# A change to a kernel

A Trainium2 kernel in raw Bass. Each change is traced through the code before it is run; then its result is given, and at the end why.

## The inputs

From the reference program:

~~~python
kernel_name = 'mk_gnn_preln_d4_gnn_r16_37f8c3'
~~~

The reference program's inputs, by name, type and shape:

~~~text
x: float32 [3125, 64]
src: int32 [103125]
dst: int32 [103125]
edge_attr_32: float32 [103125, 32]
edge_attr_64: float32 [103125, 64]
edge_weight: float32 [103125]
edge_weight_n2: float32 [103125]
L0_gnn_W: float32 [64, 64]
L0_gnn_b: float32 [64]
L0_gnn_deg_coeff: float32 [2]
L0_gnn_coeff_param: float32 [3]
L0_gnn_scale_param: float32 [1]
L1_gnn_We: float32 [32, 64]
L1_gnn_be: float32 [64]
L1_gnn_W1: float32 [64, 64]
L1_gnn_b1: float32 [64]
L1_gnn_W2: float32 [64, 64]
L1_gnn_b2: float32 [64]
L1_gnn_eps_gin: float32 []
L1_gnn_gamma: float32 [64]
L1_gnn_beta: float32 [64]
L2_gnn_node_ln_w: float32 [64]
L2_gnn_node_ln_b: float32 [64]
L2_gnn_node_W: float32 [32, 64]
L2_gnn_node_b: float32 [32]
L2_gnn_edge_ln_w: float32 [64]
L2_gnn_edge_ln_b: float32 [64]
L2_gnn_edge_W: float32 [32, 64]
L2_gnn_edge_b: float32 [32]
L2_gnn_red_ln_w: float32 [64]
L2_gnn_red_ln_b: float32 [64]
L2_gnn_red_W: float32 [64, 64]
L2_gnn_red_b: float32 [64]
L3_gnn_W_l: float32 [64, 384]
L3_gnn_W_r: float32 [64, 384]
L3_gnn_att: float32 [6, 64]
L3_gnn_bias: float32 [64]
~~~

## The kernel

This version passes the check below. Parts that the changes do not touch are left out, as marked.

~~~python
import numpy as np
from contextlib import ExitStack, contextmanager
import concourse.bass as bass
from concourse import mybir
F32 = mybir.dt.float32
I32 = mybir.dt.int32
ALU = mybir.AluOpType
ACT = mybir.ActivationFunctionType
AX = mybir.AxisListType.X
DVE = mybir.EngineType.DVE
SP = mybir.EngineType.SP
P = 128
N = 3125
E = 103125
D = 64
# ... lines 16 to 18 left out
TILES = BATCHES * B
PAIRS = BATCHES // 2
NB = -(-(N + P) // P)
NPAD = NB * P
TABLES = B
SROWS = NPAD + P
H = 6
HP = H // 2
# ... lines 27 to 30 left out
class Ctx:
# ... lines 32 to 35 left out
    def sb(self, name, shape, dtype=F32):
        return self.stack.enter_context(self.nc.sbuf_tensor(self.phase + name, shape, dtype))
    def ps(self, name, shape, dtype=F32):
        return self.stack.enter_context(self.nc.psum_tensor(self.phase + name, shape, dtype))
    def sem(self, name):
        self.used.append(self.nc.alloc_semaphore(self.phase + name))
        return self.used[-1]
    def sems(self, *names):
        return [self.sem(n) for n in names]
# ... lines 45 to 54 left out
class Chain:
    def __init__(self, engine, sem):
        self.engine, self.sem, self.count = engine, sem, 0
    def __call__(self, ins):
        self.count += 1
        ins.then_inc(self.sem, 1)
        self.engine.wait_ge(self.sem, self.count)
# ... lines 62 to 71 left out
def wait_past(engine, sem, value):
    if not isinstance(value, int) or value > 0:
        engine.wait_ge(sem, value)
def over(ap, n):
    return ap.unsqueeze(2).to_broadcast([ap.shape[0], ap.shape[1], n])
def rows_over(ap, n):
    return ap.unsqueeze(1).to_broadcast([ap.shape[0], n, ap.shape[1]])
def tiles3(ap, a=B):
# ... lines 80 to 89 stand in the diff
        base_i = c.sb("base_i", [P, TILES], I32)
        za, zb, zc = c.sb("za", [P, TILES]), c.sb("zb", [P, TILES]), c.sb("zc", [P, TILES])
        small = c.sb("small", [P, 16])
# ... lines 93 to 99 stand in the diff
            (k.W0[0:D, :], ins["W0"]), (k.W0[D:D + 1, :], ins["b0"]),
            (k.deg_coeff[:, :], ins["deg_coeff"].partition_broadcast(P)),
            (k.coeff[:, :], ins["coeff_param"].partition_broadcast(P)),
            (k.scale[:, :], ins["scale_param"].partition_broadcast(P)),
            (k.eps_gin[:, :], ins["eps_gin"].partition_broadcast(P)),
            (k.We[:, :], ins["We"]), (k.be[:, :], ins["be"].partition_broadcast(P)),
            (k.W1[:, :], ins["W1"]), (k.b1[:, :], ins["b1"]),
            (k.W2[0:D, :], ins["W2"]), (k.W2[D:D + 1, :], ins["b2"]),
            (k.gamma[:, :], ins["gamma"].partition_broadcast(P)),
            (k.beta[:, :], ins["beta"].partition_broadcast(P)),
            (k.nlw[:, :], ins["nlw"].partition_broadcast(P)),
            (k.nlb[:, :], ins["nlb"].partition_broadcast(P)),
            (k.nW[0:D, :], ins["nWT"]), (k.nW[D:D + 1, :], ins["nb"]),
            (k.elw[:, :], ins["elw"]), (k.elb[:, :], ins["elb"]),
            (k.eW[:, :], ins["eWT"]), (k.eb[:, :], ins["eb"].partition_broadcast(P)),
            (k.rlw[:, :], ins["rlw"]), (k.rlb[:, :], ins["rlb"]),
            (k.rlw_row[:, :], ins["rlw_r"].partition_broadcast(P)),
            (k.rlb_row[:, :], ins["rlb_r"].partition_broadcast(P)),
            (k.rW[0:D, :], ins["rWT"]), (k.rW[D:D + 1, :], ins["rb"]),
            (k.rb[:, :], ins["rb_v"].partition_broadcast(P)),
            (Wlr[0:D, :], ins["Wl"]), (Wlr[D:P, :], ins["Wr"]),
            (att_row[:, :], ins["att_r"].partition_broadcast(P)),
            (k.bias3[:, :], ins["bias"].partition_broadcast(P)),
        ]
        for j in range(HP):
            for o in range(2):
                loads.append((k.Wl_h[o * D:(o + 1) * D, j, :],
                              ins["Wl"][:, (2 * j + o) * D:(2 * j + o + 1) * D]))
# ... lines 128 to 140 stand in the diff
                step = Chain(pool, pool_s)
                exact = dict(allow_small_or_imprecise_dtypes=True)
                pool.iota(k.row0[:, :], pattern=[[1, P]], base=0, channel_multiplier=0, **exact)
                pool.iota(k.row1[:, :], pattern=[[1, P]], base=1, channel_multiplier=0, **exact)
                pool.iota(k.col0[:, :], pattern=[[0, 1]], base=0, channel_multiplier=1, **exact)
                pool.iota(k.col1[:, :], pattern=[[0, 1]], base=1, channel_multiplier=1, **exact)
                step(pool.iota(k.spare_row[:, :], pattern=[[0, 1]], base=NPAD, channel_multiplier=1,
# ... lines 148 to 153 stand in the diff
                act.wait_ge(act_s, 2)
                act.activation(zc[:, :], zb[:, :], ACT.Exp, scale=-1.0).then_inc(act_s, 1)
                act.activation(small[:, 2:3], small[:, 1:2], ACT.Exp, scale=-1.0).then_inc(act_s, 1)
                act.activation(k.coeff_e[:, :], k.coeff_d[:, :], ACT.Exp).then_inc(act_s, 1)
                act.wait_ge(act_s, 5)
                act.activation(zb[:, :], zc[:, :], ACT.Ln, bias=1.0).then_inc(soft_ready, 1)
                act.activation(small[:, 3:4], small[:, 2:3], ACT.Ln, bias=1.0).then_inc(soft_ready, 1)
# ... lines 161 to 167 stand in the diff
                dve.memset(k.zero_o2[:, :], 0)
                dve.memset(k.hT[D:D + 1, :], 1.0)
                step(dve.memset(k.coeff_s[:, :], 0.0))
                dve.wait_ge(loaded, 16 * len(loads))
                dve.wait_ge(pool_s, 1)
# ... lines 173 to 179 left out
                step(dve.tensor_tensor(k.ident[:, :], k.row0[:, :],
                                       k.col0[:, :].to_broadcast([P, P]), ALU.is_equal))
                step(dve.tensor_scalar(k.center[:, :], k.ident[0:D, 0:D], -1.0 / D, None, ALU.add))
# ... lines 183 to 186 left out
                dve.tensor_scalar(za[:, :], w2[:, :], k.deg_coeff[:, 0:1], k.deg_coeff[:, 1:2],
                                  ALU.mult, ALU.add).then_inc(z_ready, 1)
                step(dve.tensor_tensor(dst_f[:, :], k.src_f[:, :], dst_f[:, :], ALU.not_equal))
                step(dve.tensor_tensor(w1[:, :], w1[:, :], dst_f[:, :], ALU.mult))
                dve.wait_ge(soft_ready, 2)
# ... lines 192 to 214 left out
        with nc.psum_tensor("fold", [P, 512], F32) as fold, nc.Block() as block:
            @block.tensor
            def _(pe):
                pe.matmul(fold[0:D, 0:HALF], k.center[:, :], k.eWw[:, :], start=True, stop=True)
                pe.matmul(fold[0:D, 64:64 + D], k.center[:, :], k.rWw[:, :], start=True, stop=True)
                pe.matmul(fold[:, 128:128 + HALF], k.elb_col[:, :], k.eW[:, :],
                          start=True, stop=True)
                pe.matmul(fold[:, 192:192 + D], k.rlb_col[:, :], k.rW[0:D, :],
                          start=True, stop=True).then_inc(done, 1)
            @block.vector
            def _(dve):
                dve.wait_ge(done, 1)
                dve.tensor_copy(k.eR[:, 0:HALF], fold[0:D, 0:HALF])
                dve.tensor_copy(k.eR[:, HALF:HALF + D], k.center[:, :])
                dve.tensor_copy(k.rR[:, 0:D], fold[0:D, 64:64 + D])
# ... lines 230 to 235 stand in the diff
        self.var_ready, self.std_ready = c.sems("variance_ready", "std_ready")
        self.stat = c.sb("stat", [P, 4, NB])
        self.n_dve = self.n_act = 0
# ... lines 239 to 254 left out
def transposed(pe, k, ps, src, rows=P):
    for b in range(NB):
        last = pe.transpose(ps[0:D, b * P:(b + 1) * P], src[:, b, :], k.ident[:, :])
    return last
def node0(nc, k):
    with Ctx(nc, "node0_") as c:
        step_s, h_ready, hT_ready, hTs_ready, wh_ready, nsq_ready, nrm_ready, row_ready, stored = c.sems(
            "dve_step", "h_ready", "hT_in_psum", "hT_ready", "wh_in_psum", "norm_square_ready",
            "norm_ready", "rows_ready", "table_stored")
        norm = Norm(c, k)
        nsq = c.sb("nsq", [P, NB])
        ps = c.ps("node_ps", [P, 4096])
        with nc.Block() as block:
            @block.scalar
            def _(act):
                norm.act(act)
                act.wait_ge(nsq_ready, 1)
                act.activation(k.wh[:, :, D], nsq[:, :], ACT.Sqrt).then_inc(nrm_ready, 1)
            @block.vector
            def _(dve):
                step = Chain(dve, step_s)
                norm.dve(dve, step, k.h[:, :, :], k.x[:, :, :], k.t1[:, :, :])
                dve.tensor_scalar(k.h[:, :, :], k.h[:, :, :], 0.0, None, ALU.max).then_inc(h_ready, 1)
                dve.wait_ge(hT_ready, 1)
                dve.tensor_copy(k.hT[0:D, :], ps[0:D, 0:NPAD]).then_inc(hTs_ready, 1)
                dve.wait_ge(wh_ready, 1)
                step(dve.tensor_copy(k.wh[:, :, 0:D], tiles3(ps[:, 0:NB * D], NB)))
                step(dve.tensor_tensor(k.t1[:, :, :], k.wh[:, :, 0:D], k.wh[:, :, 0:D], ALU.mult))
                dve.tensor_reduce(nsq[:, :], k.t1[:, :, :], AX, ALU.add).then_inc(nsq_ready, 1)
            @block.tensor
            def _(pe):
                pe.wait_ge(h_ready, 1)
                transposed(pe, k, ps, k.h).then_inc(hT_ready, 1)
                pe.wait_ge(hTs_ready, 1)
                for b in range(NB):
                    last = pe.matmul(ps[:, b * D:(b + 1) * D], k.hT[:, b * P:(b + 1) * P],
                                     k.W0[:, :], start=True, stop=True)
                last.then_inc(wh_ready, 1)
# ... lines 293 to 300 stand in the diff
        got = [c.sem(f"partial_loaded{i}") for i in range(TABLES)]
        norm = Norm(c, k)
        part = [c.sb(f"partial{i}", [P, NB, D]) for i in range(4)]
        with nc.Block() as block:
            @block.sync
            def _(sp):
                for i in range(TABLES):
# ... lines 308 to 317 stand in the diff
                norm.act(act)
            @block.vector
            def _(dve):
                step = Chain(dve, step_s)
                step(dve.tensor_scalar(k.t1[:, :, :], k.wh[:, :, 0:D], k.coeff_s[:, 2:3], None, ALU.mult))
                for i in range(TABLES):
                    dve.wait_ge(got[i], 16)
                    step(dve.tensor_tensor(k.t1[:, :, :], k.t1[:, :, :], part[i % 4][:, :, :], ALU.add))
                step(dve.tensor_tensor(k.x[:, :, :], k.x[:, :, :], k.t1[:, :, :], ALU.add))
                norm.dve(dve, step, k.h[:, :, :], k.x[:, :, :], k.t1[:, :, :])
                step(dve.tensor_scalar(k.h[:, :, :], k.h[:, :, :], 0.0, None, ALU.max))
                dve.tensor_tensor(k.t1[:, :, :], k.h[:, :, :], rows_over(k.be[:, :], NB),
                                  ALU.add).then_inc(hb_ready, 1)
                for acc in k.acc:
                    dve.memset(acc, 0.0)
def node2(nc, k):
    with Ctx(nc, "node2_") as c:
        (step_s, hT_ready, gin_ready, m1_ready, r_ready, m2_ready, h_ready, zT_ready, zTs_ready,
         n_ready, l_ready, lT_ready, lTs_ready, e_ready, hn_ready, stored) = c.sems(
            "dve_step", "hT_in_psum", "gin_ready", "mlp1_in_psum", "mlp1_ready", "mlp2_in_psum",
# ... lines 338 to 340 left out
        ps = c.ps("node_ps", [P, 4096])
        chunks = [(o, min(512, NPAD - o)) for o in range(0, NPAD, 512)]
        with nc.Block() as block:
            @block.tensor
            def _(pe):
# ... lines 346 to 352 stand in the diff
                for b in range(NB):
                    last = pe.matmul(ps[:, b * D:(b + 1) * D], k.hT[:, b * P:(b + 1) * P],
                                     k.W2[:, :], start=True, stop=True)
# ... lines 356 to 359 left out
                for b in range(NB):
# ... lines 361 to 366 left out
                for b in range(NB):
                    last = pe.matmul(ps[:, b * D:(b + 1) * D], k.hT[:, b * P:(b + 1) * P],
                                     k.rW[:, :], start=True, stop=True)
                last.then_inc(e_ready, 1)
            @block.scalar
            def _(act):
                act.wait_ge(m1_ready, 1)
                act.activation(k.hT[0:D, :], ps[0:D, 0:NPAD], ACT.Relu, bias=k.b1[:, :]).then_inc(r_ready, 1)
                for _ in range(4):
                    norm.act(act)
            @block.vector
            def _(dve):
                step = Chain(dve, step_s)
# ... lines 380 to 387 stand in the diff
                step(dve.scalar_tensor_tensor(k.t1[:, :, :], k.t1[:, :, :], 0.2, k.t1[:, :, :],
                                              ALU.mult, ALU.max))
                norm.dve(dve, step, k.t2[:, :, :], k.t1[:, :, :], k.h[:, :, :])
                step(dve.tensor_tensor(k.t2[:, :, :], k.t2[:, :, :], rows_over(k.gamma[:, :], NB), ALU.mult))
                step(dve.tensor_tensor(k.t2[:, :, :], k.t2[:, :, :], rows_over(k.beta[:, :], NB), ALU.add))
                step(dve.tensor_tensor(k.x[:, :, :], k.x[:, :, :], k.t2[:, :, :], ALU.add))
                norm.dve(dve, step, k.h[:, :, :], k.x[:, :, :], k.t1[:, :, :])
                step(dve.tensor_scalar(k.h[:, :, :], k.h[:, :, :], 0.0, None, ALU.max))
                norm.dve(dve, step, k.t2[:, :, :], k.h[:, :, :], k.t1[:, :, :])
                step(dve.tensor_tensor(k.t2[:, :, :], k.t2[:, :, :], rows_over(k.nlw[:, :], NB), ALU.mult))
                dve.tensor_tensor(k.t2[:, :, :], k.t2[:, :, :], rows_over(k.nlb[:, :], NB),
                                  ALU.add).then_inc(h_ready, 1)
                dve.wait_ge(zT_ready, 1)
                dve.tensor_copy(k.hT[0:D, :], ps[0:D, 0:NPAD]).then_inc(zTs_ready, 1)
                dve.wait_ge(n_ready, 1)
                step(dve.memset(k.wh[:, :, HALF:D], 0.0))
                step(dve.tensor_copy(k.wh[:, :, 0:HALF], m2[:, :, 0:HALF]))
                dve.scalar_tensor_tensor(k.wh[:, :, 0:HALF], k.wh[:, :, 0:HALF], 0.01,
                                         k.wh[:, :, 0:HALF], ALU.mult, ALU.max).then_inc(hn_ready, 1)
                dve.wait_ge(hn_ready, 1)
                norm.dve(dve, step, k.t2[:, :, :], k.wh[:, :, 0:D], k.t1[:, :, :])
                step(dve.tensor_tensor(k.t2[:, :, :], k.t2[:, :, :], rows_over(k.rlw_row[:, :], NB), ALU.mult))
                dve.tensor_tensor(k.t2[:, :, :], k.t2[:, :, :], rows_over(k.rlb_row[:, :], NB),
                                  ALU.add).then_inc(l_ready, 1)
                dve.wait_ge(lT_ready, 1)
                dve.tensor_copy(k.hT[0:D, :], ps[0:D, 0:NPAD]).then_inc(lTs_ready, 1)
                for acc in k.acc:
                    dve.memset(acc, 0.0)
                dve.wait_ge(e_ready, 1)
                step(dve.tensor_copy(k.t1[:, :, :], m2))
                step(dve.scalar_tensor_tensor(k.local[:, :, :], k.t1[:, :, :], 0.01, k.t1[:, :, :],
                                              ALU.mult, ALU.max))
# ... lines 420 to 426 stand in the diff
    with Ctx(nc, "node3_") as c:
        step_s, a_ready, h_ready, stored = c.sems("dve_step", "sums_in_psum", "h_ready", "table_stored")
        norm = Norm(c, k)
        deg = c.sb("deg", [P, 2, NB])
        ps = c.ps("node_ps", [P, 8, 512])
        PER = 7
        with nc.Block() as block:
            @block.tensor
            def _(pe):
# ... lines 436 to 442 stand in the diff
            def _(act):
                norm.act(act)
            @block.vector
            def _(dve):
                step = Chain(dve, step_s)
                step(dve.tensor_tensor(k.acc[0], k.acc[0], k.acc[1], ALU.add))
                dve.wait_ge(a_ready, 1)
                for g in range(-(-NB // PER)):
                    b0, b1 = g * PER, min(NB, (g + 1) * PER)
                    v = tiles3(ps[:, g, 0:(b1 - b0) * (D + 1)], b1 - b0)
                    step(dve.tensor_tensor(k.t1[:, b0:b1, :], v[:, :, 0:D], k.local[:, b0:b1, :], ALU.add))
                    step(dve.tensor_scalar(deg[:, 0, b0:b1], v[:, :, D], 1.0, None, ALU.add))
                step(dve.reciprocal(deg[:, 1, :], deg[:, 0, :]))
                step(dve.tensor_tensor(k.t1[:, :, :], k.t1[:, :, :], over(deg[:, 1, :], D), ALU.mult))
                step(dve.tensor_tensor(k.x[:, :, :], k.x[:, :, :], k.t1[:, :, :], ALU.add))
                norm.dve(dve, step, k.h[:, :, :], k.x[:, :, :], k.t1[:, :, :])
                dve.tensor_scalar(k.h[:, :, :], k.h[:, :, :], 0.0, None, ALU.max).then_inc(h_ready, 1)
# ... lines 460 to 492 stand in the diff
                dve.tensor_scalar(k.h[:, :, :], k.t1[:, :, :], 0.0, None, ALU.min).then_inc(m_ready, 1)
                step(dve.tensor_scalar(k.t1[:, :, :], k.t1[:, :, :], 0.0, L, ALU.max, ALU.mult))
                step(dve.tensor_tensor(k.x[:, :, :], k.x[:, :, :], k.t1[:, :, :], ALU.add))
                dve.wait_ge(e_ready, 1)
                step(dve.tensor_scalar(k.t2[:, :, :], k.t2[:, :, :], -1.0, L * A, ALU.add, ALU.mult))
# ... lines 498 to 508 stand in the diff
        self.k, self.table, self.slot, self.free = k, table, slot, free
        self.idx = [c.sb(f"gather_idx{h}", [P, B], I32) for h in (0, 1)]
        self.gate = c.sem("pool_gate")
        self.idx_loaded = [c.sem(f"idx_loaded{h}") for h in (0, 1)]
        self.gathered = [c.sem(f"gathered{h}") for h in (0, 1)]
# ... lines 514 to 535 left out
def window_starts(nc, k, engine, t, h):
    return nc.values_load_multi_w_load_instructions(
        k.dst_i[0:1, bass.ds(t * 2 * B + h * B, B)], [engine], min_val=0, max_val=N,
        skip_runtime_bounds_check_because="dst is a node's number, 0 to N - 1, or N in the padding")[1]
# ... lines 540 to 542 left out
def edge0(nc, k):
    with Ctx(nc, "edge0_") as c:
# ... lines 545 to 558 left out
        rows_ready = [c.sem(f"rows_loaded{h}") for h in (0, 1)]
        win_ready = [c.sem(f"window_loaded{h}") for h in (0, 1)]
        scattered = [c.sem(f"scattered{h}") for h in (0, 1)]
        (oht_ready, same_ready, vw_ready, wc_ready, dup_ready, val_ready, sidx_ready, gate2) = c.sems(
            "onehot_ready", "same_ready", "weighted_ready", "dst_rows_in_psum", "sums_in_psum",
            "sums_ready", "scatter_idx_ready", "pool_gate2")
        (rank_done, last_done, stands_done, moved_done, prod_done, norms_done, dot_done, floor_done,
         recip_done, sim_done, parts_done, signed_done, weight_done) = c.sems(
# ... lines 567 to 569 left out
        ga = Gather(c, k, k.t_wh, lambda h, j: g[h][:, j, :], norms_done)
        with nc.Block() as block:
# ... lines 572 to 632 left out
            def _(act):
                act.sem_inc(val_ready, 2)
                def body(t, last):
                    for h in (0, 1):
                        n = 2 * t + h + 1
                        act.wait_ge(dup_ready, n + 2)
                        wait_past(act, scattered[h], B * 16 * t)
                        act.activation(val[h][:, :, :], dup[h][:, :, :], ACT.Copy).then_inc(val_ready, 1)
                pairs(act, body)
# ... lines 642 to 696 left out
def accumulate(nc, dve, k, ps, rows, t, h, n, added):
    for j, base in enumerate(window_starts(nc, k, DVE, t, h)):
        dve.wait_ge(added[j - 2], n if j != 1 else n + 1)
        acc = k.acc[j % 2][0:rows, bass.ds(base, P)]
        dve.tensor_tensor(acc, acc, ps[0:rows, j, :], ALU.add).then_inc(added[j], 1)
def edge1(nc, k):
    with Ctx(nc, "edge1_") as c:
# ... lines 704 to 709 left out
        ea_ready = [c.sem(f"edge_attr_loaded{h}") for h in (0, 1)]
        oh_ready, m_ready, msg_ready, sums_ready = c.sems(
            "onehot_ready", "msg_in_psum", "msg_ready", "sums_in_psum")
        ga = Gather(c, k, k.t_h, lambda h, j: g[h][:, j, :], m_ready)
        added = [c.sem(f"added{j}") for j in range(B)]
        with nc.Block() as block:
            @block.sync
            def _(sp):
                def body(t, last):
                    for h in (0, 1):
                        ga.load(sp, t, h)
                        sp.wait_ge(m_ready, 2 * t + h + 1)
                        sp.dma_start(ea[h][:, :], k.ea32[bass.ds(2 * t + h, 1)].rearrange("a f e -> (a f) e")
                                     ).then_inc(ea_ready[h], 16)
                pairs(sp, body)
            @block.gpsimd
            def _(pool):
                ga.loop(nc, pool)
            @block.tensor
            def _(pe):
                def messages(n, h, tt):
# ... lines 731 to 737 left out
                    mm.then_inc(m_ready, 1)
                pe.sem_inc(sums_ready, 2)
                pe.sem_inc(m_ready, 2)
# ... lines 741 to 755 left out
            def _(act):
                act.sem_inc(msg_ready, 2)
                def body(t, last):
                    for h in (0, 1):
                        n = 2 * t + h + 1
                        act.wait_ge(m_ready, n + 2)
                        act.wait_ge(sums_ready, n)
                        act.activation(msg[h][:, :, :], m[h][:, :, :], ACT.Relu).then_inc(msg_ready, 1)
                pairs(act, body)
            @block.vector
            def _(dve):
                dve.sem_inc(added[B - 2], 1)
                dve.sem_inc(added[B - 1], 2)
                onehot(dve, k, oh[0][:, :, :], 0, 0).then_inc(oh_ready, 1)
                def body(t, last):
                    for h in (0, 1):
                        n = 2 * t + h + 1
                        if not (last and h):
                            onehot(dve, k, oh[1 - h][:, :, :], t + h, 1 - h).then_inc(oh_ready, 1)
                        dve.wait_ge(sums_ready, n + 2)
                        accumulate(nc, dve, k, sp_[h], D, t, h, n, added)
                pairs(dve, body)
def edge2(nc, k):
    with Ctx(nc, "edge2_") as c:
# ... lines 780 to 793 left out
        ea_ready = [c.sem(f"edge_attr_loaded{h}") for h in (0, 1)]
        (hep_ready, sq1, std1_ready, inv1, he_sc, he_b, cat_ready, catTp_ready, catT_ready, rp_ready,
         sq2, std2_ready, inv2, u_sc, u_b, oh_ready, msg_ready, sums_ready, ones_ready) = c.sems(
# ... lines 797 to 801 left out
        added = [c.sem(f"added{j}") for j in range(B)]
        with nc.Block() as block:
            @block.sync
            def _(sp):
                def body(t, last):
                    for h in (0, 1):
                        ga.load(sp, t, h)
                        wait_past(sp, hep_ready, 2 * t + h - 1)
                        sp.dma_start(ea[h][:, :], k.ea64[bass.ds(2 * t + h, 1)].rearrange("a f e -> (a f) e")
                                     ).then_inc(ea_ready[h], 16)
                pairs(sp, body)
            @block.gpsimd
            def _(pool):
                ga.loop(nc, pool)
# ... lines 816 to 861 left out
            def _(act):
                def root(ps, q, n, sq, ready):
# ... lines 864 to 868 left out
                    act.activation(st[:, 3 * q + 1, :], st[:, 3 * q, :], ACT.Sqrt, bias=k.eps[:, :],
                                   scale=1.0 / D).then_inc(ready, 1)
                act.wait_ge(hep_ready, 1)
                root(hep[:, :, HALF:HALF + D], 0, 1, sq1, std1_ready)
                def body(t, first, last):
                    for h in (0, 1):
                        n = 2 * t + h + 1
                        act.wait_ge(catTp_ready, n + 2)
                        act.activation(catT[:, :], catTp[:, :], ACT.Copy).then_inc(catT_ready, 1)
# ... lines 878 to 931 left out
def edge3a(nc, k):
    with Ctx(nc, "edge3a_") as c:
# ... lines 934 to 944 left out
        rows_ready = [c.sem(f"rows_loaded{h}") for h in (0, 1)]
        win_ready = [c.sem(f"window_loaded{h}") for h in (0, 1)]
        kept = [c.sem(f"rows_kept{h}") for h in (0, 1)]
        stored = [c.sem(f"scores_stored{h}") for h in (0, 1)]
        oht_ready, hcTp_ready, hcT_ready, z_ready, terms_ready, summed, scTp_ready, scT_ready = c.sems(
# ... lines 950 to 952 left out
        with nc.Block() as block:
# ... lines 954 to 981 left out
            def _(pool):
                ga.loop(nc, pool, kept)
            @block.tensor
            def _(pe):
                pe.sem_inc(hcTp_ready, 2)
                pe.sem_inc(z_ready, 8)
# ... lines 988 to 1000 left out
                def project(n, h, q):
# ... lines 1002 to 1006 left out
                    mm.then_inc(z_ready, 1)
# ... lines 1008 to 1028 left out
            def _(act):
                act.sem_inc(hcT_ready, 1)
                act.sem_inc(scT_ready, 1)
                def turned(n, h):
                    act.wait_ge(hcTp_ready, n + 2)
                    act.wait_ge(z_ready, 4 * n)
                    act.activation(hcT[h][:, :], hcTp[:, :], ACT.Copy).then_inc(hcT_ready, 1)
                def store(n, h, at, tt):
                    act.wait_ge(scTp_ready, n + 2)
                    wait_past(act, stored[h], 16 * tt)
                    act.activation(scT[h][:, :], scTp[:, :], ACT.Copy).then_inc(scT_ready, 1)
                    act.wait_ge(scT_ready, n + 1)
                    act.dma_start(k.scores_d[:, bass.ds(at, 1)].rearrange("h a b e -> h (a b) e"),
                                  scT[h][:, :]).then_inc(stored[h], 16)
# ... lines 1043 to 1056 left out
                for h in (0, 1):
                    act.wait_ge(stored[h], 16 * PAIRS)
            @block.vector
            def _(dve):
# ... lines 1061 to 1069 left out
                def weigh(n, q):
                    dve.wait_ge(z_ready, 4 * (n - 1) + q + 9)
# ... lines 1072 to 1075 left out
                def sum_terms(n, h, half):
                    dve.wait_ge(terms_ready, 4 * (n - 1) + 2 * half + 4)
# ... lines 1078 to 1096 left out
def softmax(nc, k):
    Q = P
    sc = k.accT[0:Q, 0:H * TILES].rearrange("p (h e) -> p h e", h=H)
    with Ctx(nc, "softmax_") as c:
# ... lines 1101 to 1105 left out
        src = c.sb("src", [Q, TILES], I32)
# ... lines 1107 to 1112 left out
        loaded, step_s, edge_ready, edgeT_ready, carryT_ready, carry_ready, m_ready, p_ready, a_ready, stored = c.sems(
            "loaded", "dve_step", "edge_ready", "edge_t_ready", "carry_t_ready", "carry_ready",
            "shifted_ready", "exp_ready", "alpha_ready", "alpha_stored")
        ps = c.ps("carry_ps", [P, 512])
        with nc.Block() as block:
            @block.sync
            def _(sp):
                runs = k.scores_d.rearrange("h n b e -> h (n b e)").rearrange("h (q e) -> q h e", q=Q)
                sp.dma_start(sc, runs).then_inc(loaded, 16)
                sp.dma_start(ids[:, 0:TILES], k.dst_seq[0:Q * TILES].rearrange("(q e) -> q e", q=Q)
                             ).then_inc(loaded, 16)
                sp.dma_start(ids[:, TILES:TILES + 2],
                             k.dst_seq[TILES:TILES + Q * TILES].rearrange("(q e) -> q e", q=Q)[:, 0:2]
                             ).then_inc(loaded, 16)
                sp.dma_start(src[:, :], k.src_run[:, :]).then_inc(loaded, 16)
                sp.wait_ge(a_ready, 1)
                sp.dma_start(runs, mx[:, :, :]).then_inc(stored, 16)
                sp.wait_ge(stored, 16)
            @block.tensor
            def _(pe):
                for i, (a, o) in enumerate([(1, 0), (H, 0), (H, 2), (H, 0), (H, 2)]):
                    pe.wait_ge(edge_ready, i + 1)
                    pe.transpose(ps[0:a, 0:Q], edge[:, 0, 0:a], k.ident[0:Q, 0:Q])
                    pe.transpose(ps[0:a, P:P + Q], edge[:, 1, 0:a], k.ident[0:Q, 0:Q]
                                 ).then_inc(edgeT_ready, 1)
                    pe.wait_ge(carryT_ready, i + 1)
                    pe.transpose(ps[0:Q, 256:256 + a], carryT[0:a, o:o + Q], k.ident[0:a, 0:a]
                                 ).then_inc(carry_ready, 1)
            @block.scalar
            def _(act):
                act.wait_ge(m_ready, 1)
                act.activation(sc, mx[:, :, :], ACT.Exp).then_inc(p_ready, 1)
            @block.vector
            def _(dve):
# ... lines 1147 to 1169 left out
                dve.wait_ge(loaded, 64)
# ... lines 1171 to 1182 left out
                dve.tensor_tensor(mx[:, :, :], sc, mx[:, :, :], ALU.subtract).then_inc(m_ready, 1)
# ... lines 1184 to 1190 left out
def edge3b(nc, k):
    POOL_T, ACT_T = range(0, 5), range(5, 8)
    with Ctx(nc, "edge3b_") as c:
# ... lines 1194 to 1200 left out
        raw_ready = [c.sem(f"alpha_loaded{h}") for h in (0, 1)]
        st_ready = [c.sem(f"rows_loaded{h}") for h in (0, 1)]
        alp_ready, al_ready, hp_pool, hp_act, oh_ready, zeroed = c.sems(
            "alpha_in_psum", "alpha_ready", "weighted_by_gpsimd",
            "weighted_by_scalar", "onehot_ready", "second_accumulator_zeroed")
        summed = [c.sem(f"sums_in_psum{j}") for j in range(B)]
        added = [c.sem(f"added{j}") for j in range(B)]
# ... lines 1208 to 1213 left out
        with nc.Block() as block:
            @block.sync
            def _(sp):
                def body(t, last):
                    for h in (0, 1):
                        n = 2 * t + h + 1
                        at = bass.ds(2 * t + h, 1)
                        sp.wait_ge(alp_ready, n)
                        sp.dma_start(raw[h][:, :], k.scores_d[:, at].rearrange("h a b e -> h (a b) e")
                                     ).then_inc(raw_ready[h], 16)
                        for used in (hp_pool, hp_act):
                            sp.wait_ge(used, n)
                        sp.dma_start(st[h][:, :, :], k.kept[at].rearrange("a p (b d) -> (a p) b d", b=B)
                                     ).then_inc(st_ready[h], 16)
                pairs(sp, body)
            @block.gpsimd
            def _(pool):
                nc.gpsimd.memset(k.accT2[:, :], 0.0).then_inc(zeroed, 1)
                pool.sem_inc(hp_pool, 2)
                def body(t, last):
                    for h in (0, 1):
                        n = 2 * t + h + 1
                        pool.wait_ge(st_ready[h], 16 * (t + 1))
                        pool.wait_ge(summed[B - 1], n)
                        pool.wait_ge(al_ready, n)
                        weigh(nc.gpsimd, h, POOL_T).then_inc(hp_pool, 1)
                pairs(pool, body)
# ... lines 1241 to 1283 left out
            def _(dve):
# ... lines 1285 to 1297 left out
                def body(t, last):
                    for h in (0, 1):
# ... lines 1300 to 1302 left out
                        for j, base in enumerate(window_starts(nc, k, DVE, t, h)):
                            dve.wait_ge(summed[j], n + 2 if j == B - 1 else n)
                            dve.wait_ge(added[j - 2], n + starts[j - 2] - (j < 2))
                            acc = acc3[j % 2][:, :, bass.ds(base, P)]
                            dve.tensor_tensor(acc, acc, sums[j % 4][:, :, :], ALU.add).then_inc(added[j], 1)
                pairs(dve, body)
def build(nc, ins, out, stop=99):
    k = Kept()
    dram = lambda name, shape: nc.dram_tensor(name, shape, F32).ap()
    k.t_wh = dram("table_wh", (NPAD, WH))
    k.t_h = dram("table_h", (NPAD, D))
    k.t_hn = dram("table_hn", (NPAD, HALF))
    k.t_h3 = dram("table_h3", (NPAD, D))
    k.kept = dram("kept_rows", (BATCHES, P, B * D))
    k.scores_d = dram("scores_by_head", (H, BATCHES, B, P))
    k.scatter_sums = [dram(f"scatter_sums{i}", (SROWS, D)) for i in range(TABLES)]
    k.src_run = ins["src_run"]
    k.src_t, k.dst_row, k.src_row, k.ea32, k.ea64, k.dst_seq = (
        ins["src_t"], ins["dst_row"], ins["src_row"], ins["ea32"], ins["ea64"], ins["dst_seq"])
    with Ctx(nc) as c:
        k.x = c.sb("x", [P, NB, D])
        k.h = c.sb("h", [P, NB, D])
        k.t1 = c.sb("t1", [P, NB, D])
        k.wh = c.sb("wh", [P, NB, WH])
        k.local = c.sb("local", [P, NB, D])
        k.accT = c.sb("accT", [P, HP * NPAD])
# ... lines 1329 to 1335 left out
        k.ident = c.sb("ident", [P, P])
# ... lines 1337 to 1354 left out
        k.eps1 = c.sb("eps1", [P, 1])
        k.We = c.sb("We", [32, D])
        k.be = c.sb("be", [P, D])
        k.W1 = c.sb("W1", [D, D])
# ... lines 1359 to 1378 left out
        k.Wl_h = c.sb("Wl_h", [P, HP, D])
        k.eWw = c.sb("eWw", [D, HALF])
        k.rWw = c.sb("rWw", [D, D])
        k.eR = c.sb("eR", [D, HALF + D])
        k.rR = c.sb("rR", [D, 2 * D])
        k.ec = c.sb("ec", [P, HALF])
# ... lines 1385 to 1390 stand in the diff
        setup(nc, k, ins)
        node0(nc, k)
        edge0(nc, k)
# ... lines 1394 to 1400 left out
        if stop > 3:
            edge3a(nc, k)
            softmax(nc, k)
            with Ctx(nc, "layer3_") as layer:
                k.accT2 = layer.sb("accT2", [P, HP * NPAD])
                edge3b(nc, k)
                node4(nc, k, out)
def kernel(x, src, dst, edge_attr_32, edge_attr_64, edge_weight, edge_weight_n2, L0_gnn_W, L0_gnn_b,
# ... lines 1409 to 1415 left out
    def padded(a, rows, fill=0):
        a = np.asarray(a)
        out = np.full((rows,) + a.shape[1:], fill, a.dtype)
# ... lines 1419 to 1431 left out
    seq = np.full((BATCHES + 1) * ROWS, -2, np.int32)
    seq[0] = -1
    seq[1:1 + BATCHES * ROWS] = padded(dst, TILES * P, N)
    arrays = {
        "x": padded(x, NPAD),
        "src_t": by_tile(src), "dst_t": by_tile(dst, N),
        "src_row": padded(src, TILES * P).reshape(BATCHES, ROWS),
        "src_run": padded(src, TILES * P).reshape(P, TILES),
        "dst_row": padded(dst, TILES * P, N).reshape(BATCHES, ROWS), "dst_seq": seq,
# ... lines 1441 to 1444 left out
        "We": L1_gnn_We, "be": vec(L1_gnn_be), "W1": L1_gnn_W1, "b1": col(L1_gnn_b1),
# ... lines 1446 to 1458 left out
    ins = {name[3:]: nc.dram_tensor(name, a.shape, mybir.dt.from_np(a.dtype), kind="ExternalInput").ap()
           for name, a in arrays.items()}
    out = nc.dram_tensor("out", (N, D), F32, kind="ExternalOutput").ap()
    build(nc, ins, out)
    return _run(nc, [arrays], core_ids=[0]).results[0]["out"]
~~~

## The check

Each version is built for the chip and then run in the instruction-level simulator with its race detector on. The run must end, and the outputs must be finite and agree with the reference within bounds. A version can fail by a data race, a semaphore race, a deadlock, NaN or inf, wrong values, a read of memory that it has not written, or a refusal by the build. The simulator fills memory that was never written with NaN and refuses most reads of bytes that still belong to an earlier tile.

## Change 1, to the kernel above

~~~diff
--- before.py
+++ after.py
@@ -80,10 +80,10 @@
     return ap.rearrange("p (a b) -> p a b", a=a)
 def setup(nc, k, ins):
     with Ctx(nc, "setup_") as c:
-        loaded, chain_s, pool_s, act_s, cleared, zero_ready, z_ready, soft_ready, done = c.sems(
-            "params_loaded", "dve_step", "pool_step", "act_step", "tables_cleared", "zeros_ready",
+        loaded, chain_s, pool_s, act_s, zero_ready, z_ready, soft_ready, done = c.sems(
+            "params_loaded", "dve_step", "pool_step", "act_step", "zeros_ready",
             "softplus_arg_ready", "softplus_parts_ready", "spare")
-        zeros = c.sb("zeros", [P, SROWS // P * D])
+        zeros = k.accT[:, 0:SROWS // P * D]
         w2 = c.sb("deg_v", [P, TILES])
         w1 = c.sb("adj_v", [P, TILES])
         dst_f = c.sb("dst_f", [P, TILES])
@@ -93,7 +93,7 @@
         Wlr, att_row, tmp = c.sb("Wlr", [P, H * D]), c.sb("att_row", [P, H * D]), c.sb("tmp", [P, H * D])
         Watt = c.sb("Watt", [P, H])
         loads = [
-            (k.x[:, :, :], ins["x"].rearrange("(b p) d -> p b d", p=P)),
+            (k.x[:, :, :], ins["x"].rearrange("(p b) d -> p b d", p=P)),
             (k.src_i[:, :], ins["src_t"]), (k.dst_i[:, :], ins["dst_t"]),
             (w1[:, :], ins["w_t"]), (w2[:, :], ins["w2_t"]),
             (base_i[:, :], ins["dst_t"][0:1, :].to_broadcast([P, TILES])),
@@ -128,13 +128,12 @@
         with nc.Block() as block:
             @block.sync
             def _(sp):
-                for dst, src in loads:
+                for dst, src in loads[0::2]:
                     sp.dma_start(dst, src).then_inc(loaded, 16)
                 sp.wait_ge(zero_ready, 1)
                 for i in range(TABLES):
                     sp.dma_start(k.scatter_sums[i].rearrange("(p r) d -> p (r d)", p=P),
-                                 zeros[:, :]).then_inc(cleared, 16)
-                sp.wait_ge(cleared, 16 * TABLES)
+                                 zeros).then_inc(k.tables_cleared, 16)
                 sp.wait_ge(loaded, 16 * len(loads))
             @block.gpsimd
             def _(pool):
@@ -148,6 +147,8 @@
                                **exact))
             @block.scalar
             def _(act):
+                for dst, src in loads[1::2]:
+                    act.dma_start(dst, src).then_inc(loaded, 16)
                 act.wait_ge(z_ready, 1)
                 act.activation(zb[:, :], za[:, :], ACT.Abs).then_inc(act_s, 1)
                 act.activation(small[:, 1:2], small[:, 0:1], ACT.Abs).then_inc(act_s, 1)
@@ -161,7 +162,7 @@
             @block.vector
             def _(dve):
                 step = Chain(dve, chain_s)
-                dve.memset(zeros[:, :], 0.0).then_inc(zero_ready, 1)
+                dve.memset(zeros, 0.0).then_inc(zero_ready, 1)
                 dve.memset(k.eps[:, :], 1e-5)
                 dve.memset(k.zero_i[:, :], 0)
                 dve.memset(k.zero_o[:, :], 0)
@@ -230,6 +231,8 @@
                 dve.tensor_copy(k.rR[:, D:2 * D], k.center[:, :])
                 dve.tensor_tensor(k.ec[:, :], fold[:, 128:128 + HALF], k.eb[:, :], ALU.add)
                 dve.tensor_tensor(k.rc[:, :], fold[:, 192:192 + D], k.rb[:, :], ALU.add)
+def block_columns(ap, b):
+    return ap.rearrange("p (q b) -> p b q", b=NB)[:, b, :]
 class Norm:
     def __init__(self, c, k):
         self.k = k
@@ -293,8 +296,9 @@
             @block.sync
             def _(sp):
                 sp.wait_ge(nrm_ready, 1)
-                sp.dma_start(k.t_wh.rearrange("(b p) d -> p b d", p=P), k.wh[:, :, :]).then_inc(stored, 16)
+                sp.dma_start(k.t_wh.rearrange("(p b) d -> p b d", p=P), k.wh[:, :, :]).then_inc(stored, 16)
                 sp.wait_ge(stored, 16)
+                sp.wait_ge(k.tables_cleared, 16 * TABLES)
 def node1(nc, k):
     with Ctx(nc, "node1_") as c:
         step_s, hb_ready, stored = c.sems("dve_step", "hb_ready", "table_stored")
@@ -308,10 +312,10 @@
                     if i >= 4:
                         sp.wait_ge(step_s, i - 2)
                     sp.dma_start(part[i % 4][:, :, :],
-                                 k.scatter_sums[i][0:NPAD, :].rearrange("(b p) d -> p b d", p=P)
+                                 k.scatter_sums[i][0:NPAD, :].rearrange("(p b) d -> p b d", p=P)
                                  ).then_inc(got[i], 16)
                 sp.wait_ge(hb_ready, 1)
-                sp.dma_start(k.t_h.rearrange("(b p) d -> p b d", p=P), k.t1[:, :, :]).then_inc(stored, 16)
+                sp.dma_start(k.t_h.rearrange("(p b) d -> p b d", p=P), k.t1[:, :, :]).then_inc(stored, 16)
                 sp.wait_ge(stored, 16)
             @block.scalar
             def _(act):
@@ -346,7 +350,7 @@
                 transposed(pe, k, ps, k.h).then_inc(hT_ready, 1)
                 pe.wait_ge(gin_ready, 1)
                 for o, w in chunks:
-                    last = pe.matmul(ps[0:D, o:o + w], k.W1[:, :], k.accT[0:D, o:o + w],
+                    last = pe.matmul(ps[0:D, o:o + w], k.W1[:, :], k.acc[1][0:D, o:o + w],
                                      start=True, stop=True)
                 last.then_inc(m1_ready, 1)
                 pe.wait_ge(r_ready, 1)
@@ -380,8 +384,10 @@
                 step(dve.tensor_scalar(k.eps1[:, :], k.eps_gin[:, :], 1.0, None, ALU.add))
                 step(dve.tensor_tensor(k.acc[0][0:D, :], k.acc[0][0:D, :], k.acc[1][0:D, :], ALU.add))
                 dve.wait_ge(hT_ready, 1)
-                dve.scalar_tensor_tensor(k.accT[0:D, 0:NPAD], ps[0:D, 0:NPAD], k.eps1[0:D, :],
-                                         k.accT[0:D, 0:NPAD], ALU.mult, ALU.add).then_inc(gin_ready, 1)
+                dve.scalar_tensor_tensor(k.acc[1][0:D, :].rearrange("p (b q) -> p b q", b=NB),
+                                         ps[0:D, 0:NPAD].rearrange("p (b q) -> p b q", b=NB), k.eps1[0:D, :],
+                                         k.acc[0][0:D, :].rearrange("p (q b) -> p b q", b=NB),
+                                         ALU.mult, ALU.add).then_inc(gin_ready, 1)
                 dve.wait_ge(m2_ready, 1)
                 m2 = tiles3(ps[:, 0:NB * D], NB)
                 step(dve.tensor_copy(k.t1[:, :, :], m2))
@@ -420,7 +426,7 @@
             @block.sync
             def _(sp):
                 sp.wait_ge(hn_ready, 1)
-                sp.dma_start(k.t_hn.rearrange("(b p) d -> p b d", p=P),
+                sp.dma_start(k.t_hn.rearrange("(p b) d -> p b d", p=P),
                              k.wh[:, :, 0:HALF]).then_inc(stored, 16)
                 sp.wait_ge(stored, 16)
 def node3(nc, k):
@@ -436,7 +442,7 @@
                 pe.wait_ge(step_s, 1)
                 for b in range(NB):
                     o = b % PER * (D + 1)
-                    last = pe.matmul(ps[:, b // PER, o:o + D + 1], k.accT[0:D + 1, b * P:(b + 1) * P],
+                    last = pe.matmul(ps[:, b // PER, o:o + D + 1], block_columns(k.acc[0], b),
                                      k.ident[0:D + 1, 0:D + 1], start=True, stop=True)
                 last.then_inc(a_ready, 1)
             @block.scalar
@@ -460,33 +466,51 @@
             @block.sync
             def _(sp):
                 sp.wait_ge(h_ready, 1)
-                sp.dma_start(k.t_h3.rearrange("(b p) d -> p b d", p=P), k.h[:, :, :]).then_inc(stored, 16)
+                sp.dma_start(k.t_h3.rearrange("(p b) d -> p b d", p=P), k.h[:, :, :]).then_inc(stored, 16)
                 sp.wait_ge(stored, 16)
 def node4(nc, k, out):
     L = 1.0507009873554805
     A = 1.6732632423543772
     with Ctx(nc, "node4_") as c:
-        step_s, o_ready, m_ready, e_ready, x_ready, stored = c.sems(
-            "dve_step", "heads_in_psum", "negative_part_ready", "exp_ready", "x_ready", "out_stored")
-        ps = c.ps("node_ps", [P, 2048])
+        step_s, one_summed, two_summed, oT_ready, copied, o_ready, m_ready, e_ready, x_ready, stored = c.sems(
+            "dve_step", "summed_by_gpsimd", "summed_by_vector", "heads_t_in_psum", "heads_t_ready", "heads_in_psum", "negative_part_ready", "exp_ready", "x_ready", "out_stored")
+        ps = c.ps("node_ps", [P, 4096])
+        oT = k.accT2[0:D, 0:NPAD]
+        def part(acc, j):
+            return acc[:, j * NPAD:(j + 1) * NPAD]
         with nc.Block() as block:
+            @block.gpsimd
+            def _(pool):
+                nc.gpsimd.tensor_tensor(part(k.accT, 1), part(k.accT, 1), part(k.accT2, 1),
+                                        ALU.add).then_inc(one_summed, 1)
             @block.tensor
             def _(pe):
+                for i, (j, ready, count) in enumerate([(0, two_summed, 1), (2, two_summed, 2), (1, one_summed, 1)]):
+                    pe.wait_ge(ready, count)
+                    for o in range(0, NPAD, 512):
+                        w = min(512, NPAD - o)
+                        last = pe.matmul(ps[0:D, o:o + w], k.Wl_h[:, j, :], part(k.accT, j)[:, o:o + w],
+                                         start=(i == 0), stop=(i == HP - 1))
+                last.then_inc(oT_ready, 1)
+                pe.wait_ge(copied, 2)
                 for b in range(NB):
-                    for j in range(HP):
-                        for acc in (k.accT, k.accT2):
-                            last = pe.matmul(ps[:, b * D:(b + 1) * D],
-                                             acc[:, j * NPAD + b * P:j * NPAD + (b + 1) * P],
-                                             k.Wl_h[:, j, :], start=(j == 0 and acc is k.accT),
-                                             stop=(j == HP - 1 and acc is k.accT2))
+                    last = pe.matmul(ps[:, b * D:(b + 1) * D], block_columns(oT, b), k.ident[0:D, 0:D],
+                                     start=True, stop=True)
                 last.then_inc(o_ready, 1)
             @block.scalar
             def _(act):
+                act.wait_ge(oT_ready, 1)
+                act.activation(oT[:, 0:NPAD // 2], ps[0:D, 0:NPAD // 2], ACT.Copy).then_inc(copied, 1)
                 act.wait_ge(m_ready, 1)
                 act.activation(k.t2[:, :, :], k.h[:, :, :], ACT.Exp).then_inc(e_ready, 1)
             @block.vector
             def _(dve):
                 step = Chain(dve, step_s)
+                for j in (0, 2):
+                    dve.tensor_tensor(part(k.accT, j), part(k.accT, j), part(k.accT2, j),
+                                      ALU.add).then_inc(two_summed, 1)
+                dve.wait_ge(oT_ready, 1)
+                dve.tensor_copy(oT[:, NPAD // 2:NPAD], ps[0:D, NPAD // 2:NPAD]).then_inc(copied, 1)
                 dve.wait_ge(o_ready, 1)
                 step(dve.tensor_tensor(k.t1[:, :, :], tiles3(ps[:, 0:NB * D], NB),
                                        rows_over(k.bias3[:, :], NB), ALU.add))
@@ -498,11 +522,12 @@
                 dve.tensor_tensor(k.x[:, :, :], k.x[:, :, :], k.t2[:, :, :], ALU.add).then_inc(x_ready, 1)
             @block.sync
             def _(sp):
-                full = N // P
+                full = N // NB
                 sp.wait_ge(x_ready, 1)
-                sp.dma_start(out[0:full * P, :].rearrange("(b p) d -> p b d", p=P),
-                             k.x[:, 0:full, :]).then_inc(stored, 16)
-                sp.dma_start(out[full * P:N, :], k.x[0:N - full * P, full, :]).then_inc(stored, 16)
+                sp.dma_start(out[0:full * NB, :].rearrange("(p b) d -> p b d", b=NB),
+                             k.x[0:full, :, :]).then_inc(stored, 16)
+                sp.dma_start(out[full * NB:N, :].rearrange("(p b) d -> p b d", p=1),
+                             k.x[full:full + 1, 0:N - full * NB, :]).then_inc(stored, 16)
                 sp.wait_ge(stored, 32)
 class Gather:
     def __init__(self, c, k, table, slot, free):
@@ -1385,6 +1410,7 @@
         k.rc = c.sb("rc", [P, D])
         k.elb_col = c.sb("elb_col", [D, P])
         k.rlb_col = c.sb("rlb_col", [D, P])
+        k.tables_cleared = c.sem("tables_cleared")
         k.hT = k.accT[0:D + 1, NPAD:2 * NPAD]
         k.acc = [k.accT[0:D + 1, 0:NPAD], k.accT[0:D + 1, 2 * NPAD:3 * NPAD]]
         k.t2 = k.accT[:, 2 * NPAD:2 * NPAD + NB * D].rearrange("p (b d) -> p b d", b=NB)
~~~

### Trace

1. Hunks in order.
   - setup: `cleared` is dropped, `zeros` becomes `k.accT[:, 0:SROWS // P * D]`, and `x` is loaded as `"(p b) d"`.
   - setup: loads are split over sync and scalar. The table clears increment `k.tables_cleared`, with no wait in setup.
   - `block_columns` is new.
   - node0: the store layout changes, and `sp.wait_ge(k.tables_cleared, 16 * TABLES)` is added.
   - node1: partial loads and the `t_h` store change layout.
   - node2: the gin result goes to `k.acc[1]` through permuted views, the W1 matmul reads it, and the `t_hn` store changes.
   - node3: `lhsT` is strided, and the `t_h3` store changes.
   - node4: GpSimd and Vector sum the accumulators, PSUM grows to 4096 columns, and there is a transposed product, two copies, a second matmul and a new output split.
   - build: `k.tables_cleared` is allocated.

2. Sizes. `NB = ceil(3253/128) = 26`, `NPAD = 3328`, `SROWS = 3456`, and 3456/128·64 = 1728. `zeros` is accT columns 0 to 1727. `hT` starts at 3328 and `t2` at 6656, so neither overlaps. `scatter_sums[i]` as `"(p r) d -> p (r d)"` is [128, 1728], the same shape.

3. Can anything overwrite `zeros` while the clears still read it? The printed setup and node0 lines write `hT` in accT and nothing in columns 0 to 1727. The memset precedes the DMAs through `zero_ready`. The first later users of the tables and of `k.acc` are in edge0 and node1, after node0's block. Sync waits there for all eight or so clears, 16 each, before the block ends. The semaphore belongs to the outer `Ctx`, so setup's exit does not take it. Setup lines 173-179 and 192-214 are left out.

4. Split loads: both queues increment `loaded`. Vector and sync each wait for `16 * len(loads)`, the full total over both slices, so no partial count is accepted. Scalar's first compute waits for `z_ready`, which Vector gives after its own `loaded` wait. Plain DMAs from the scalar queue are legal.

5. Layout: x[p, b] is node 26p+b. Each table store with `"(p b) d"` puts that at row 26p+b, so gathers and windows by node number still hit. The scatter tables are indexed by node, and node1 reads them the same way. The printed partition-block stores are all changed: t_wh, t_h, t_hn, t_h3 and out.

6. node2: `transposed` writes PSUM column 128b+q from h[q, b], node 26q+b. The accumulator has column n for node n. View `"p (q b) -> p b q"` reads column 26q+b at position (b, q). The PSUM and output views `"p (b q) -> p b q"` use 128b+q. For b=1, q=2 this is column 130 against accumulator column 53 = 26·2+1; for b=25, q=127 both give 3327. All agree. One input is in PSUM and one in SBUF, each starting at partition 0, which is legal.

7. Output `k.acc[1]`: its old contents were consumed by the preceding `step(...)` add. It overlaps `t2` (columns 6656 to 8319). The first `t2` write is in a norm after `m2_ready`. PE issues those W2 matmuls after the W1 matmuls that read `k.acc[1]`, and matmuls complete in program order. The overlap closes on `dve.wait_ge(m2_ready, 1)`. The W1 output keeps order 128b+q, so relu into hT and the W2 slices give node 26q+b on partition q.

8. node3: `block_columns(k.acc[0], b)` is [65, 128] with step 26, starting at b; the last column for b=25 is 3327. As `lhsT` against a 65-wide identity it gives [128, 65]. PE waits `step_s` 1 for the accumulator sum. Partition q, block b matches `k.local`. The step is along the free dimension, so it only affects speed.

9. node4 sums: part j is columns 3328j to 3328j+3327. Vector handles 0 and 2, GpSimd handles 1, and both are SBUF only. PE takes j=0 at `two_summed` 1, j=2 at 2, and j=1 at `one_summed` 1. Each semaphore has one incrementing engine. Sum then multiply by `Wl_h` equals the old six-term product.

10. PSUM groups: chunks 0, 512, ... 3072 (the last 256 wide) take banks 0 to 6. Each bank has a single group, with start at i=0 and stop at i=2. Seven open groups in different banks do not clear one another. 4096 columns are 16 KiB, exactly eight banks; edge3b's context has exited by then.

11. `oT` is accT2[0:64, 0:3328]. Vector's read of accT2 part 0 finished before `two_summed` 1, which PE awaited before reaching `oT_ready`, so Scalar's overwrite is ordered. GpSimd's part 1 starts at column 3328 and is also finished. `t2` overlaps accT part 2, but `ACT.Exp` waits `m_ready`, which follows `o_ready`.

12. The two copies: Scalar reads PSUM columns 0 to 1663 and Vector reads 1664 to 3327, both released by `oT_ready`. 1664/512 = 3.25, so bank 3 (1536 to 2047) is read by both, in quadrants 0 and 1, and nothing orders them. The Trainium skill's PSUM page counts read against read by two engines on one bank and quadrant as a collision when simultaneous. In time, Vector starts in bank 3 and needs 384 columns, about 400 ns at 0.96 GHz plus the fixed part. Scalar reaches column 1536 only after about 1280 ns at 0.833 ns each. Started together they do not meet. No bytes are shared and neither writes PSUM, so this is a hazard only if the check treats a shared bank as a conflict between reads. It remains the one open point.

13. After the copies: PE waits `copied` 2, one increment from each engine, so the full total is needed. It then overwrites banks 0 to 3 (26·64 = 1664 columns, eight blocks per bank, none crossing a bank). Each block is a complete start/stop group. `block_columns(oT, b)` picks 26q+b, so partition q holds the right node.

14. Output: full = 3125//26 = 120, giving 3120 rows from x[0:120]. The remaining 5 rows are x[120:121, 0:5], nodes 3120 to 3124. There are two DMAs and a wait for 32.

15. Weighing: the permutation is consistent at every printed place, the waits count out, and lifetimes in accT close. The riskiest new access is the shared bank 3 between the Scalar and Vector reads, disjoint in bytes and separated in time by the traversal order. PE's reuse of those banks is closed by `pe.wait_ge(copied, 2)`. The forecast is a pass, with a bank conflict as the main alternative.

Verdict before the run: it passes the check (chance of passing: 76 in 100).

### Result

The version failed with a data race.

~~~text
PsumBankConflict: PSUM bank conflict (core 0): Activation READ(node4_node_ps) and the earlier DVE READ(node4_node_ps) both use PSUM bank 3, partitions 0-31, and nothing orders them: the earlier instruction is DVE instruction #6481 and engine Activation is only synchronized with DVE instructions through #6480.
Prior Instruction I-7036 : DVE TensorCopy wait:S[node4_heads_t_in_psum]>=1 out=[dt.float32@layer3_accT2_set+1664:[[9984, 64], [1, 1664]]] in=[dt.float32@node4_node_ps_set+1664:[[4096, 64], [1, 1664]]]  update:S[node4_heads_t_ready]++1
Current Instruction I-7028 : ACT Activation wait:S[node4_heads_t_in_psum]>=1 out=[dt.float32@layer3_accT2_set:[[9984, 64], [1, 1664]]] in=[dt.float32@node4_node_ps_set:[[4096, 64], [1, 1664]], 0, 1, 0] func=ActivationFunctionType.Copy  update:S[node4_heads_t_ready]++1
~~~

## Trying a fix

Step 12 found this fault: the Activation read #I-7028 covers columns 0 to 1663 and the DVE read #I-7036 starts at 1664, so both use bank 3. Both wait only for `heads_t_in_psum`. Splitting at column 1536, a bank boundary, separates them.

~~~diff
--- before.py
+++ after.py
@@ -501,5 +501,5 @@
             def _(act):
                 act.wait_ge(oT_ready, 1)
-                act.activation(oT[:, 0:NPAD // 2], ps[0:D, 0:NPAD // 2], ACT.Copy).then_inc(copied, 1)
+                act.activation(oT[:, 0:3 * 512], ps[0:D, 0:3 * 512], ACT.Copy).then_inc(copied, 1)
                 act.wait_ge(m_ready, 1)
                 act.activation(k.t2[:, :, :], k.h[:, :, :], ACT.Exp).then_inc(e_ready, 1)
@@ -511,5 +511,5 @@
                                       ALU.add).then_inc(two_summed, 1)
                 dve.wait_ge(oT_ready, 1)
-                dve.tensor_copy(oT[:, NPAD // 2:NPAD], ps[0:D, NPAD // 2:NPAD]).then_inc(copied, 1)
+                dve.tensor_copy(oT[:, 3 * 512:NPAD], ps[0:D, 3 * 512:NPAD]).then_inc(copied, 1)
                 dve.wait_ge(o_ready, 1)
                 step(dve.tensor_tensor(k.t1[:, :, :], tiles3(ps[:, 0:NB * D], NB),
~~~

Scalar now reads banks 0 to 2 and Vector banks 3 to 6. The ranges still cover all 3328 columns once, and `pe.wait_ge(copied, 2)` still needs both copies before PE overwrites banks 0 to 3. No semaphore count or allocation changes. The remaining risk is a fault in the second product, the final sums or the output split that the first message hid; their orders and node numbering recount correctly, so a pass is likely. Chance of passing: 93 in 100.

The patched version passed the check.

The pass confirms that the bank 3 conflict was the failing version's only finding under this check; it was not run on a chip. The patch cures the fault: no bank is read by both copies, and no wait was added. The two copies may still overlap and every part of the change stays. It gives up only the equal split, now 1536 columns against 1792. The printed code shows no other place to mend.

## Why change 1 failed

The deciding rule is the check's, and the Trainium skill's PSUM page agrees: PSUM is guarded by bank and quadrant, reads against reads included, even at disjoint columns. `oT_ready` puts both copies after PE's matmuls but does not order them against each other.

Before the change, Vector alone read node4's PSUM, after `o_ready`, and Scalar read only `k.h`.

A chip is harmed only if the accesses coincide. By the skill's rates Vector leaves bank 3 about 400 ns into its stream, while Scalar needs about 1280 ns to reach it. No wait guarantees that gap, so harm is unclear, and it was not tested on a chip.

The trace in hindsight. Step 12 went wrong. It found the exact pair, bank and quadrants, wrote "nothing orders them", and then let estimated rates stand in for an order: "Started together they do not meet." It left open whether the check counts two reads of one bank as a conflict, and the forecast then took the favourable answer. Its clause "this is a hazard only if the check treats a shared bank as a conflict between reads" is false: two such reads that coincide collide on the chip too, whatever the check does.

The reader had enough to decide. The check runs a race detector, and the skill page names Scalar-read against Vector-read as a collision even at disjoint columns. An unordered pair of that kind is a finding whatever the estimated times.

Step 15 repeated the error by counting "separated in time by the traversal order" towards a pass. `pe.wait_ge(copied, 2)`, also cited there, protects PE's later writes and says nothing about the two readers.

To carry over. When a change splits the columns of one PSUM region between two engines and both use the same 32-partition quadrant, count the cut column from a bank's start and divide it by 512 fp32. If it falls inside a bank, move it to a bank boundary or order the two accesses with a semaphore, even when both only read. A timing estimate is not an order.
